# A change to a kernel

A Trainium2 kernel in raw Bass. Each change is traced through the code before it is run; then its result is given, and at the end why.

## The inputs

The reference program's inputs, by name, type and shape:

~~~text
x: float32 [8, 256, 256]
ctx_2048: float32 [8, 64, 256]
itok_Sx4_0_63: int32 [256, 4]
L0_xattn_desc_router: float32 [64, 256]
L0_xattn_W_q: float32 [256, 256]
L0_xattn_b_q: float32 [256]
L0_ffn_router_w: float32 [16, 256]
L0_ffn_e_bias: float32 [16]
L0_ffn_gate_up_proj: float32 [16, 192, 256]
L0_ffn_down_proj: float32 [16, 256, 96]
L0_ffn_shared_gate_w: float32 [96, 256]
L0_ffn_shared_up_w: float32 [96, 256]
L0_ffn_shared_down_w: float32 [256, 96]
L1_xattn_context_lens: int32 [1]
L1_xattn_Wq: float32 [256, 256]
L1_xattn_bq: float32 [256]
L1_xattn_gq: float32 [256]
L1_xattn_Wk: float32 [256, 256]
L1_xattn_bk: float32 [256]
L1_xattn_gk: float32 [256]
L1_xattn_Wv: float32 [256, 256]
L1_xattn_bv: float32 [256]
L1_xattn_Wk_img: float32 [256, 256]
L1_xattn_bk_img: float32 [256]
L1_xattn_gk_img: float32 [256]
L1_xattn_Wv_img: float32 [256, 256]
L1_xattn_bv_img: float32 [256]
L1_xattn_Wo: float32 [256, 256]
L1_xattn_bo: float32 [256]
L1_ffn_w_gate: float32 [8, 256]
L1_ffn_w1: float32 [8, 704, 256]
L1_ffn_w2: float32 [8, 256, 704]
L1_ffn_w3: float32 [8, 704, 256]
~~~

## The kernel

This version passes the check below. Parts that the changes do not touch are left out, as marked.

~~~python
import math
from contextlib import ExitStack
import numpy as np
import concourse.bass as bass
from concourse import mybir
F32 = mybir.dt.float32
BF16 = mybir.dt.bfloat16
F32R = mybir.dt.float32r
I32 = mybir.dt.int32
ALU = mybir.AluOpType
ACT = mybir.ActivationFunctionType
AX = mybir.AxisListType
P = 128
B, S, D = 8, 256, 256
KD = D // P
NT = B * S // P
TB = S // P
NK = 64
TOPK_SETS = 4
E0, I0 = 16, 96
C0 = E0 * I0 // P + 1
E1, I1 = 8, 704
C1 = -(-I1 // P)
H, HD = 16, 16
NEG = -3.0e38
FOUND = 3.0e38
ROUND = 12582912.0
Q_IN = 128
Q_OUT = 65536.0
HALF1 = I1 // 2
W13 = 2 * I1
WE = KD * W13 + C1 * D
TOP1 = 2
NBLK = (TOP1 * NT * P - E1) // P + E1
NSRC = TOP1 * NT
COLS = NBLK + NBLK % 2
BATCH = 4
HALF = H // 4 * NK
def exp_coefficients(degree=8):
    z = np.linspace(-1, 0, 4001)
    c = np.polynomial.chebyshev.Chebyshev.fit(z, np.exp(z), degree, domain=[-1, 0])
    return [float(v) for v in c.convert(kind=np.polynomial.Polynomial).coef]
def program(nc, x_in, ctx_in, ctxT_in, itok_in, descT_in, wq0_in, bq0_in, rw0_in, ebias_in,
            gu0_in, dn0_in, wq1_in, bq1_in, gq1_in, wk1_in, bk1_in, gk1_in, wv1_in, bv1_in,
            wo1_in, bo1_in, wg1_in, wexp_in, out_rows):
    with ExitStack() as st:
        def sb(name, shape, dt=F32):
            return st.enter_context(nc.sbuf_tensor(name, shape, dt))
        def sem(name):
            return st.enter_context(nc.semaphore(name))
        x_sb = sb("x_sb", [P, NT, D])
        late = 5 * WE
        GU0 = 2 * E0 * I0 + 2 * I0
        def parts_over(*places):
            with ExitStack() as scope:
                found, at = [], 0
                for name, first, columns in places:
                    if first > at:
                        scope.enter_context(nc.sbuf_tensor(f"before_{name}", [P, first - at], F32))
                    found.append(scope.enter_context(nc.sbuf_tensor(name, [P, columns], F32R)))
                    at = first + columns
            return found
        xn_high_mem, = parts_over(("xn_high", 0, KD * NT * P))
        xmem = sb("xmem", [P, NT * D])
        xn_low_mem, dn_high_mem, h_low_mem, gu_high_mem, gu_low_mem, dn_low_mem, h_high_mem = parts_over(
            ("xn_low", 0, KD * NT * P), ("dn_high", 5120, C0 * D), ("h_low", 12800, 2 * 512),
            ("gu_high", 13888, KD * GU0), ("gu_low", late, KD * GU0), ("dn_low", late + KD * GU0, C0 * D),
            ("h_high", late + KD * GU0 + C0 * D + 2048, 2 * 512))
        wexp = sb("wexp", [P, E1 * WE])
        onehot_mem, placed_mem = parts_over(("onehot", 2176, 2 * BATCH * P), ("placed", 3200, 2 * BATCH * 3 * COLS))
        arena = sb("arena", [P, 4224])
        def view(tensor, first, *shape):
            v = tensor[:, first:first + int(np.prod(shape))]
            names = "abcd"[:len(shape)]
            if len(shape) > 1:
                v = v.rearrange(f"p ({' '.join(names)}) -> p {' '.join(names)}",
                                **dict(zip(names[:-1], shape)))
            return v
        xnT = view(xmem, 0, KD, NT * P)
        xr = view(xmem, 0, NT, D)
        ctxT = view(wexp, 0, KD, B, 2, NK)
        wkv = view(wexp, 2048, KD, 2, D)
        ksq = view(wexp, 3072, KD, B * NK)
        kvar = view(wexp, 4096, B * NK // P)
        krst = view(wexp, 4100, B * NK // P)
        kdiag = view(wexp, 4608, B * NK // P, P)
        bv_row = wexp[0:1, 5120:5120 + D]
# ... lines 88 to 99 left out
        gu_high = view(gu_high_mem, 0, KD, GU0)
        gu_low = view(gu_low_mem, 0, KD, GU0)
        dn0 = view(wexp, late + KD * GU0, C0, D)
        dn_high = view(dn_high_mem, 0, C0, D)
        dn_low = view(dn_low_mem, 0, C0, D)
        xn_high = view(xn_high_mem, 0, KD, NT * P)
        xn_full = view(wexp, 0, KD, NT * P)
        xn_low = view(xn_low_mem, 0, KD, NT * P)
        sg0 = view(wexp, late + KD * GU0 + C0 * D, 2, 512)
        hm0 = view(wexp, late + KD * GU0 + C0 * D + 1024, 2, 512)
        h_high = view(h_high_mem, 0, 2, 512)
        h_low = view(h_low_mem, 0, 2, 512)
        last = 7 * WE
        kbd = view(wexp, last, 2, KD * HALF)
        pT = view(wexp, last + 2048, 2, 8, P)
# ... lines 115 to 138 left out
        key = view(arena, 1280, NT, E1)
        zz = view(arena, 1408, NT, E1)
        po = view(arena, 1536, NT, E1)
        keep = view(arena, 1664, NT, E1)
        slot = view(arena, 1792, NT, E1)
        cum = view(arena, 1920, 2, NT, E1)
        xt1 = view(arena, 0, 2, KD, P)
        sg1 = view(arena, 512, I1)
        h1 = view(arena, 1216, I1)
        hT = view(arena, 2176, C1, P)
        xg = view(arena, 2944, 2, D)
        yb = view(arena, 3456, 2, D)
        onehot = view(onehot_mem, 0, 2, BATCH, P)
        placed = view(placed_mem, 0, 2, BATCH, 3 * COLS)
        incolumn = view(arena, 0, 2, BATCH, COLS)
        ident = sb("ident", [P, P])
        identb = sb("identb", [P, P], BF16)
        ones = sb("ones", [P, P])
# ... lines 157 to 172 left out
        ebias = sb("ebias", [P, E0])
        wq1 = sb("wq1", [P, KD, D])
        wo1 = sb("wo1", [P, KD, D])
        vecs = sb("vecs", [P, 4, KD])
        gg = sb("gg", [P, KD])
        wg1 = sb("wg1", [P, KD, E1])
        kT = sb("kT", [P, KD, B * NK])
        vbd = sb("vbd", [P, B, H // 2, 2 * HD])
        ssel = sb("ssel", [P, KD, 2 * HD])
        srep0 = sb("srep0", [P, P])
        hmask = sb("hmask", [P, H // 2])
        gmask = sb("gmask", [P, H // 4])
        pmask = sb("pmask", [P, 2])
# ... lines 186 to 203 left out
        blk_i = sb("blk_i", [P, NBLK], I32)
        m1 = sb("m1", [P, NT])
        ps = st.enter_context(nc.psum_tensor("ps", [P, 8 * 512], F32))
        def bank(i, n=1):
            return ps[:, 512 * i:512 * (i + n)]
# ... lines 209 to 216 left out
        blk_ready, counted, fill_done, gg_ready = sem("blk_ready"), sem("counted"), sem("fill_done"), sem("gg_ready")
# ... lines 218 to 227 left out
        d_added, d_columns, d_down, d_hT = sem("d_added"), sem("d_columns"), sem("d_down"), sem("d_hT")
        d_hidden, d_logits, d_max, d_onehot = sem("d_hidden"), sem("d_logits"), sem("d_max"), sem("d_onehot")
        d_placed, d_silu, d_step, d_turned = sem("d_placed"), sem("d_silu"), sem("d_step"), sem("d_turned")
        d_up, d_values, d_xt, d_xturned = sem("d_up"), sem("d_values"), sem("d_xt"), sem("d_xturned")
        d_y = sem("d_y")
        dve_const = sem("dve_const")
        in_bo, in_ctx, in_exp0, in_exp7 = sem("in_bo"), sem("in_ctx"), sem("in_exp0"), sem("in_exp7")
# ... lines 235 to 239 left out
        ln_stats, ln_turned, ln_var = sem("ln_stats"), sem("ln_turned"), sem("ln_var")
        pool_fill, pool_slot, pool_step = sem("pool_fill"), sem("pool_slot"), sem("pool_step")
        s_mask, sel_done = sem("s_mask"), sem("sel_done")
        v_psum, v_ready = sem("v_psum"), sem("v_ready")
        x_new = sem("x_new")
        xr_rows, xr_shift = sem("xr_rows"), sem("xr_shift")
        xn_rows = nc.dram_tensor("xn_rows", ((NT + 1) * P, D), F32, kind="Internal").ap()
        xg_in = [sem("xg_in0"), sem("xg_in1")]
        XA, XB, XC = NT, NT + NT // 2, 2 * NT + NT // 2
        NG = NT // 4
        def each(eng, n, lead, step, body):
            for i in range(lead):
                body(i, i)
            with eng.Fori(0, (n - lead) // step) as turn:
                for j in range(step):
                    body(turn * step + (lead + j), lead + j)
        block = st.enter_context(nc.Block())
        @block.sync
        def _(sp):
            x_v = x_in.rearrange("b (j p) d -> p (b j) d", p=P)
            half = 2 * TB
            rows_v = out_rows.rearrange("(t p) d -> p t d", p=P)
            sp.dma_start(x_sb[:, 0:half, :], x_v[:, 0:half, :]).then_inc(in_x0, 16)
            sp.dma_start(x_sb[:, half:NT, :], x_v[:, half:NT, :]).then_inc(in_x1, 16)
            sp.dma_start(wq0, wq0_in.rearrange("(k p) n -> p k n", p=P)).then_inc(in_set0, 16)
            sp.dma_start(descT, descT_in.rearrange("(k p) n -> p k n", p=P)).then_inc(in_set0, 16)
            sp.dma_start(bq0[:, :], bq0_in).then_inc(in_set0, 16)
            sp.dma_start(itok[:, :, :], itok_in.rearrange("(j p) k -> p j k", p=P)).then_inc(in_itok, 16)
            sp.dma_start(ctx_sb, ctx_in.rearrange("b n d -> n b d")).then_inc(in_ctx, 16)
            for k in range(KD):
                for m, src in enumerate((wk1_in, wv1_in)):
                    sp.dma_start(wkv[:, k, m, :], src[k * P:(k + 1) * P, :]).then_inc(in_kv, 16)
                for r in range(2):
                    sp.dma_start(ctxT[:, k, :, r, :], ctxT_in[k * P:(k + 1) * P, :].rearrange(
                        "p (b n) -> p b n", b=B)).then_inc(in_kv, 16)
            for m, src in enumerate((bq1_in, gq1_in, bk1_in, gk1_in)):
                sp.dma_start(vecs[:, m, :], src).then_inc(in_kv, 16)
            sp.dma_start(bv_row, bv1_in.unsqueeze(0)).then_inc(in_kv, 16)
            sp.dma_start(rw0[:, :, :], rw0_in.rearrange("(k p) n -> p k n", p=P)).then_inc(in_rest, 16)
            sp.dma_start(ebias[:, :], ebias_in.partition_broadcast(P)).then_inc(in_rest, 16)
            for k in range(KD):
                sp.dma_start(gu0[:, k, :], gu0_in[k * P:(k + 1) * P, :]).then_inc(in_ffn0, 16)
            sp.dma_start(dn0, dn0_in).then_inc(in_ffn0, 16)
            sp.dma_start(wq1[:, :, :], wq1_in.rearrange("(k p) n -> p k n", p=P)).then_inc(in_rest, 16)
            sp.dma_start(wo1[:, :, :], wo1_in.rearrange("(k p) n -> p k n", p=P)).then_inc(in_rest, 16)
            sp.dma_start(wg1[:, :, :], wg1_in.rearrange("(k p) n -> p k n", p=P)).then_inc(in_rest, 16)
            xn_v = xn_rows.rearrange("(t p) d -> p t d", p=P)
            sp.wait_ge(pool_fill, 1)
            sp.dma_start(xn_v[:, NT, :], filler).then_inc(fill_done, 16)
            sp.dma_start(rows_v[:, NT, :], filler).then_inc(rest_done, 16)
            sp.wait_ge(b_down, 4 * C0)
            sp.dma_start(bo_rows, bo1_in.partition_broadcast(P)).then_inc(in_bo, 16)
            for e in range(7):
                sp.dma_start(wexp[:, e * WE:(e + 1) * WE], wexp_in[:, e, :]).then_inc(in_exp0, 16)
            sp.wait_ge(x_new, XC)
            sp.dma_start(wexp[:, last:last + WE], wexp_in[:, 7, :]).then_inc(in_exp7, 16)
            sp.dma_start(rows_v[:, 0:NT, :], x_sb[:, :, :]).then_inc(res_done, 16)
            for q in range(NT // 4):
                sp.wait_ge(xr_rows, 4 * (q + 1))
                sp.dma_start(xn_v[:, 4 * q:4 * (q + 1), :], xr[:, 4 * q:4 * (q + 1), :]).then_inc(xn_stored, 16)
            sp.wait_ge(rest_done, 16)
            sp.wait_ge(fill_done, 16)
            sp.wait_ge(res_done, 16)
            sp.wait_ge(xn_stored, 16 * NT // 4)
            sp.wait_ge(d_added, 16 * NBLK)
        @block.gpsimd
        def _(pool):
            pool.memset(ident[:, :], 0.0).then_inc(pool_step, 1)
            pool.memset(ones[:, :], 1.0).then_inc(pool_step, 1)
            pool.memset(hmask[:, :], 1.0).then_inc(pool_step, 1)
            pool.memset(mhalf[:, :], -0.5).then_inc(pool_step, 1)
            pool.iota(iota[:, :], [[1, P]], base=0, channel_multiplier=0,
                      allow_small_or_imprecise_dtypes=True).then_inc(pool_step, 1)
            pool.wait_ge(pool_step, 5)
            pool.affine_select(out=ident[:, :], in_=ident[:, :], compare_op=ALU.not_equal, fill=1.0,
# ... lines 315 to 325 left out
            pool.iota(token[:, :], [[P, NT]], base=-NT * P, channel_multiplier=1,
                      allow_small_or_imprecise_dtypes=True).then_inc(pool_slot, 1)
            pool.iota(norow[:, :], [[0, 1]], base=NT * P, channel_multiplier=1,
                      allow_small_or_imprecise_dtypes=True).then_inc(pool_slot, 1)
            pool.iota(blkno[:, :], [[1, COLS]], base=0, channel_multiplier=0,
                      allow_small_or_imprecise_dtypes=True).then_inc(pool_slot, 1)
# ... lines 332 to 340 left out
            def power_of(norm, b):
                pool.wait_ge(ln_var, norm * B + b + 1)
                pool.tensor_tensor(rstd[:, bass.ds(b * TB, TB)], ve[:, bass.ds(b * TB, TB)],
                                   mhalf[:, 0:1].broadcast_to([P, TB]), ALU.pow).then_inc(ln_rstd, 1)
            def power(norm):
                each(pool, B, 0, 2, lambda b, k: power_of(norm, b))
# ... lines 347 to 350 left out
            for part in range(3):
                pool.wait_ge(pool_step, 10 + part)
                pool.affine_select(out=v, in_=v, compare_op=ALU.not_equal, fill=1.0, base=-32 * part,
                                   pattern=[[-1, E0], [0, I0]], channel_multiplier=1).then_inc(pool_step, 1)
            for k in range(KD):
                pool.wait_ge(w_high, k + 1)
                pool.tensor_tensor(gu_low[:, k, :], gu0[:, k, :], gu_high[:, k, :].bitcast(F32),
                                   ALU.subtract).then_inc(w_low, 1)
            pool.wait_ge(k_var, 1)
            pool.tensor_tensor(krst, kvar, mhalf[:, 0:1].broadcast_to([P, B * NK // P]), ALU.pow).then_inc(k_pow, 1)
            power(1)
            def low_rows(b):
                pool.wait_ge(b_routed, b + 1)
                pair = slice(b * S, (b + 1) * S)
                pool.tensor_tensor(xn_low[:, :, pair], xn_full[:, :, pair], xn_high[:, :, pair].bitcast(F32),
                                   ALU.subtract).then_inc(b_low, 1)
            for b in range(2):
                low_rows(b)
            pool.wait_ge(w_high, KD + 1)
            pool.tensor_tensor(dn_low, dn0, dn_high.bitcast(F32), ALU.subtract).then_inc(w_low, 1)
            for b in range(2, B):
                low_rows(b)
            power(2)
            def diagonal(b, k):
                if k >= 2:
                    pool.wait_ge(c_scores, (b - 1) * TB)
                for m in range(KD):
                    pool.tensor_tensor(
                        kbd[:, k % 2, m * HALF:(m + 1) * HALF].rearrange("p (h n) -> p h n", h=H // 4),
                        kT[:, m:m + 1, bass.ds(b * NK, NK)].broadcast_to([P, H // 4, NK]),
                        gmask[:, :].unsqueeze(2).broadcast_to([P, H // 4, NK]),
                        ALU.mult).then_inc(c_kbd, 1)
            pool.wait_ge(g_mask, 1)
            pool.wait_ge(x_new, XB)
            pool.wait_ge(k_scaled, KD)
            for b in range(2):
                diagonal(b, b)
            pool.wait_ge(in_bo, 16)
            def add_bias(b, k):
                pool.wait_ge(ln_rows, 2 * B + b + 1)
                o = x_sb[:, bass.ds(b * TB, TB), :]
                pool.tensor_tensor(o, o, bo_rows.unsqueeze(1).broadcast_to([P, TB, D]), ALU.add).then_inc(c_biased, 1)
# ... lines 393 to 405 left out
                def over(a):
                    return a[:, :, :].bitcast(F32).rearrange("p w t -> p (w t)")[:, n * BATCH:(n + 1) * BATCH].unsqueeze(
                        2).broadcast_to([P, BATCH, COLS])
# ... lines 409 to 414 left out
            def fetch(i):
                if i >= 2:
                    pool.wait_ge(d_xturned, i - 1)
                pool.indirect_dma_start(
                    out=xg[:, i % 2, :], out_offset=None, in_=xn_rows,
                    in_offset=bass.IndirectOffsetOnAxis(ap=slot_row[:, i:i + 1], axis=0)).then_inc(xg_in[i % 2], 16)
            def add_rows(i):
                pool.wait_ge(d_y, i + 1)
                if i:
                    pool.wait_ge(d_added, 16 * i)
                pool.indirect_dma_start(
                    out=out_rows, out_offset=bass.IndirectOffsetOnAxis(ap=slot_row[:, i:i + 1], axis=0),
                    in_=yb[:, i % 2, :], in_offset=None, compute_op=ALU.add).then_inc(d_added, 16)
# ... lines 428 to 439 left out
        def _(act):
            def copy_batch(norm, b, k):
                act.wait_ge(ln_turned, norm * B + b + 1)
                act.activation(xnT[:, :, bass.ds(b * S, S)],
                               bank(bank_of[norm] or k % 2).rearrange("p (k n) -> p k n", k=KD),
                               ACT.Copy).then_inc(ln_copied, 1)
            def copy_rows(norm):
                each(act, B, 0, 2, lambda b, k: copy_batch(norm, b, k))
# ... lines 448 to 466 left out
            for q in range(NT // 4):
                act.wait_ge(a_turned, q + 1)
                act.activation(wT[:, q * 512:(q + 1) * 512], bank(4 + q % 2)[0:NK, :], ACT.Copy).then_inc(a_wT, 1)
            act.activation(dn_high, dn0, ACT.Copy).then_inc(w_high, 1)
            def copy_parts(b, k):
                act.wait_ge(ln_turned, B + b + 1)
                rows = bank(k % 2).rearrange("p (k n) -> p k n", k=KD)
                act.activation(xn_full[:, :, bass.ds(b * S, S)], rows, ACT.Copy)
                act.activation(xn_high[:, :, bass.ds(b * S, S)], rows, ACT.Copy).then_inc(ln_copied, 1)
            each(act, B, 0, 2, copy_parts)
            act.wait_ge(b_routed, B)
            act.activation(sc0, bank(3)[:, 0:NT * E0].rearrange("p (t e) -> p t e", t=NT), ACT.Sigmoid).then_inc(b_sig, 1)
            for g in range(4):
                act.wait_ge(b_turned, g + 1)
                act.activation(cT[:, g * 512:(g + 1) * 512], bank(4 + g % 2).bitcast(BF16)[0:96, 0:512],
                               ACT.Copy).then_inc(b_cT, 1)
            def silu_group(g, k):
                for c in range(C0):
                    i, rows = g * C0 + c, P if c < C0 - 1 else I0
                    act.wait_ge(b_up, i + 1)
                    if k or c >= 2:
                        act.wait_ge(b_prod, i if c == 0 else i - 1)
                    act.activation(sg0[0:rows, c % 2, :], bank(c % 2)[0:rows, :], ACT.Silu).then_inc(b_silu, 1)
                    if k and c in (9, 11):
                        copy_batch(2, g * 2 - 2 + (c - 9) // 2, 0)
            each(act, NG, 1, 1, silu_group)
            act.wait_ge(in_rest, 16 * 5)
            def queries(b, k):
                act.wait_ge(c_q, b + 1)
                if k >= 2:
                    act.wait_ge(c_ssq, b - 1)
                for m in range(KD):
                    act.activation(sqT[:, k % 2, m, :], bank(2 + k % 2)[:, m * S:(m + 1) * S], ACT.Square,
                                   bias=vecs[:, 0, m:m + 1]).then_inc(c_sq, 1)
                    act.activation(xnT[:, m, bass.ds(b * S, S)], bank(2 + k % 2)[:, m * S:(m + 1) * S],
                                   ACT.Identity, bias=vecs[:, 0, m:m + 1]).then_inc(c_qT, 1)
# ... lines 503 to 509 left out
            def pick_tile(t, k):
                if k >= 2:
                    act.wait_ge(c_scores, t - 1)
                act.activation(qt[:, k % 2, :, :], xnT[:, :, bass.ds(t * P, P)], ACT.Copy).then_inc(c_qt, 1)
            def exp_scores(t, k):
                act.wait_ge(c_shift, t + 1)
                if k == 0:
                    act.wait_ge(c_rq, 1)
                if k >= 1:
                    act.wait_ge(c_turned, t)
                act.activation(probs, shift, ACT.Exp, scale=rq[:, bass.ds(t, 1)]).then_inc(c_probs, 1)
            def copy_probs(t, k):
                act.wait_ge(c_turned, t + 1)
                if k >= 2:
                    act.wait_ge(c_pv, t - 1)
                act.activation(pT[:, k % 2, :, :], bank(2, 2).rearrange("p (c n) -> p c n", c=8),
                               ACT.Copy).then_inc(c_pT, 1)
            def copy_values(t):
                act.wait_ge(c_pv, t + 1)
                if t:
                    act.wait_ge(c_att, t)
                act.activation(attU, bank(4)[:, 0:D], ACT.Copy).then_inc(c_attU, 1)
            act.wait_ge(c_qT, B * KD)
            pick_tile(0, 0)
# ... lines 534 to 544 left out
            copy_batch(3, B - 1, 1)
            act.wait_ge(d_logits, 1)
            act.wait_ge(xr_shift, 1)
            with act.Fori(0, NT) as t:
                act.activation(xr[:, t, 0:D], x_sb[:, t, :], ACT.Identity, bias=nmr[:, bass.ds(t, 1)],
                               scale=rstd[:, bass.ds(t, 1)]).then_inc(xr_rows, 1)
            def copy_slot_rows(i, k):
                act.wait_ge(d_xturned, i + 1)
                act.activation(xt1[:, k % 2, :, :], bank(7)[:, 0:D].rearrange("p (k n) -> p k n", k=KD),
                               ACT.Copy).then_inc(d_xt, 1)
            def block_act(i, k, more=True):
                act.wait_ge(d_up, i + 1)
                if k:
                    act.wait_ge(d_hidden, i)
                act.activation(sg1.rearrange("p (a n) -> p a n", a=2),
                               bank(0, 2).rearrange("p (a n) -> p a n", a=2)[:, :, 0:HALF1],
                               ACT.Silu).then_inc(d_silu, 1)
                if more:
                    copy_slot_rows(i + 1, k + 1)
                act.wait_ge(d_turned, i + 1)
                act.activation(hT[:, 0:C1 - 1, :], bank(4, 2)[:, 0:(C1 - 1) * P].rearrange("p (c n) -> p c n", n=P),
                               ACT.Copy).then_inc(d_hT, 1)
                act.activation(hT[0:64, C1 - 1, :], bank(4, 2)[0:64, (C1 - 1) * P:C1 * P], ACT.Copy).then_inc(d_hT, 1)
            copy_slot_rows(0, 0)
            each(act, NBLK - 1, 2, 2, block_act)
            block_act(NBLK - 1, 2, False)
        @block.tensor
        def _(pe):
            def turn_rows(norm, b, k):
# ... lines 574 to 647 left out
            def route(b):
                pe.wait_ge(ln_copied, B + b + 1)
                for t in range(b * TB, (b + 1) * TB):
                    for k in range(KD):
                        mm = pe.matmul(bank(3)[:, t * E0:(t + 1) * E0], xn_full[:, k, t * P:(t + 1) * P], rw0[:, k, :],
                                       start=(k == 0), stop=(k == KD - 1))
                mm.then_inc(b_routed, 1)
# ... lines 655 to 666 left out
            def in_parts(out, high, low, rows_high, rows_low, start, stop):
                pe.matmul(out, high, rows_high, start=start, stop=False, skip_group_check=True)
                pe.matmul(out, high, rows_low, start=False, stop=False, skip_group_check=True)
                return pe.matmul(out, low, rows_high, start=False, stop=stop, skip_group_check=True)
# ... lines 671 to 721 left out
            def queries(b, k):
                pe.wait_ge(ln_copied, 2 * B + b + 1)
                if k >= 2:
                    pe.wait_ge(c_qT, (b - 1) * KD)
                for m in range(KD):
                    for h in range(KD):
                        mm = pe.matmul(bank(2 + k % 2)[:, m * S:(m + 1) * S], wq1[:, h, m * P:(m + 1) * P],
                                       xnT[:, h, bass.ds(b * S, S)], start=(h == 0), stop=(h == KD - 1))
                mm.then_inc(c_q, 1)
            def squares(b, k):
                pe.wait_ge(c_sq, b * KD + KD)
                for j in range(TB):
                    for m in range(KD):
                        mm = pe.matmul(bank(7)[:, bass.ds(b * TB + j, 1)], sqT[:, k % 2, m, j * P:(j + 1) * P],
                                       ones[:, 0:1], start=(m == 0), stop=(m == KD - 1))
                mm.then_inc(c_ssq, 1)
            def queries_squares(b, k):
                queries(b, k)
                if k == 1:
                    pe.wait_ge(x_new, XB)
                if k >= 1:
                    squares(b - 1, k - 1)
# ... lines 744 to 764 left out
            def turn_probs(t, k):
                pe.wait_ge(c_probs, t + 1)
                if k:
                    pe.wait_ge(c_pT, t)
                for c in range(8):
                    mm = pe.transpose(bank(2, 2)[:, c * P:(c + 1) * P], probs[:, c * P:(c + 1) * P], ident[:, :])
                mm.then_inc(c_turned, 1)
# ... lines 772 to 790 left out
            def spread_recs(t):
                pe.wait_ge(c_rec, t + 1)
                if t == 0:
                    pe.wait_ge(rep_done, 2 * KD)
                for m in range(KD):
                    mm = pe.matmul(bank(5)[:, m * P:(m + 1) * P], srep1 if m else srep0[:, :], rec1, start=True, stop=True)
                mm.then_inc(c_spread, 1)
            def project(t, k):
                pe.wait_ge(c_att, t + 1)
                if k:
                    pe.wait_ge(x_new, t + XB)
                for m in range(KD):
                    mm = pe.matmul(bank(6)[:, 0:D], attT[:, m * P:(m + 1) * P], wo1[:, m, :], start=(m == 0), stop=(m == KD - 1))
                mm.then_inc(c_proj, 1)
# ... lines 805 to 834 left out
            pe.matmul(bank(5)[:, 0:NT * E1], ones[:, :], keep.rearrange("p t e -> p (t e)"),
                      start=True, stop=True).then_inc(counted, 1)
            for n in range(NSRC):
                if n % BATCH == 0:
# ... lines 839 to 844 left out
            def turn_slots(i, k):
                pe.wait_ge(xg_in[k % 2], ((i // 2) * 16 if isinstance(i, int) else (i - k % 2) * 8) + 16)
                if k:
                    pe.wait_ge(d_xt, i)
                for h in range(KD):
                    mm = pe.transpose(bank(7)[:, h * P:(h + 1) * P], xg[:, k % 2, h * P:(h + 1) * P], ident[:, :])
                mm.then_inc(d_xturned, 1)
            def up1(i, k, expert):
                pe.wait_ge(d_xt, i + 1)
                if k:
                    pe.wait_ge(d_hidden, i)
                for part in range(2):
                    for half in range(2):
                        for h in range(KD):
                            col = h * W13 + part * I1 + half * HALF1
                            mm = pe.matmul(bank(2 * part + half)[:, 0:HALF1], xt1[:, k % 2, h, :],
                                           wexp[:, bass.ds(expert + col, HALF1)], start=(h == 0), stop=(h == KD - 1))
                mm.then_inc(d_up, 1)
            def turn_hidden(i, k):
                pe.wait_ge(d_hidden, i + 1)
                if k:
                    pe.wait_ge(d_hT, i * 2)
                for c in range(C1):
                    n = min(P, I1 - c * P)
                    mm = pe.transpose(bank(4, 2)[0:n, c * P:(c + 1) * P], h1[:, c * P:c * P + n], ident[:, :])
                mm.then_inc(d_turned, 1)
            def down1(i, k, expert):
                pe.wait_ge(d_hT, i * 2 + 2)
                if k:
                    pe.wait_ge(d_y, i)
                for c in range(C1):
                    n = min(P, I1 - c * P)
                    mm = pe.matmul(bank(6)[:, 0:D], hT[0:n, c, :], wexp[0:n, bass.ds(expert + (KD * W13 + c * D), D)],
                                   start=(c == 0), stop=(c == C1 - 1))
                mm.then_inc(d_down, 1)
            def expert_of(i):
                at = blk_i[0:1, i:i + 1] if isinstance(i, int) else blk_i[0:1, bass.ds(i, 1)]
                return pe.value_load(at, min_val=0, max_val=(E1 - 1) * WE)
            def block_pe(i, k, more=True):
                up1(i, k, expert_of(i))
                if k:
                    down1(i - 1, k - 1, expert_of(i - 1))
                if more:
                    turn_slots(i + 1, k + 1)
                turn_hidden(i, k)
            pe.wait_ge(in_exp0, 16 * 7)
            pe.wait_ge(in_exp7, 16)
            turn_slots(0, 0)
            pe.wait_ge(blk_ready, 1)
            each(pe, NBLK - 1, 2, 2, block_pe)
            block_pe(NBLK - 1, 2, False)
            down1(NBLK - 1, 2, expert_of(NBLK - 1))
        @block.vector
        def _(dve):
            def stats(norm, b):
                dve.memset(carrier[:, :], 0.0)
                for j in range(TB):
                    dve.bn_stats(st6[:, j, :], x_sb[:, b * TB + j, :]).then_inc(ln_stats, 1)
                dve.wait_ge(ln_stats, (norm * B + b) * TB + TB)
                dve.memset(carrier[:, :], 0.0)
# ... lines 905 to 925 left out
            def first_norm(b, k):
                if k == 2:
                    dve.wait_ge(in_x1, 16)
                stats(0, b)
                if k >= 1:
                    rows_of(0, b - 1, k - 1)
# ... lines 932 to 977 left out
            def mix_values(b, k):
                dve.wait_ge(v_psum, b + 1)
                o = vbd[:, b, :, :].rearrange("p a (r n) -> p a r n", r=2)
                half = pmask[:, :].unsqueeze(1)
                dve.tensor_tensor(o, bank(4 + k % 2)[:, 0:D].rearrange("p (a r n) -> p a r n", a=8, r=2),
                                  half.unsqueeze(3).broadcast_to([P, 8, 2, HD]), ALU.mult).then_inc(v_ready, 1)
# ... lines 984 to 993 left out
            def weigh_sets(t, k):
                dve.wait_ge(a_exp, t + 1)
                dve.wait_ge(a_picked, t + 1)
                dve.scalar_tensor_tensor(out=ms[:, t, :], in0=picked[:, t, :], scalar=1.0e38, in1=ex[:, t, :],
                                         op0=ALU.is_gt, op1=ALU.mult, accum_out=sums[:, bass.ds(t, 1)]).then_inc(a_wts, 1)
# ... lines 999 to 1061 left out
            def add_ffn0(g):
                dve.wait_ge(b_down, g * C0 + C0)
                for j in range(2):
                    t = g * 4 + j * 2
                    o = x_sb[:, bass.ds(t, 2), :].rearrange("p t d -> p (t d)")
                    dve.tensor_tensor(o, o, bank(6 + j), ALU.add).then_inc(x_new, 1)
# ... lines 1068 to 1102 left out
            def maxima(t):
                dve.wait_ge(c_scores, t + 1)
                dve.tensor_reduce(mx1[:, :], bank(0, 2).rearrange("p (h n) -> p h n", h=H), AX.X,
                                  ALU.max).then_inc(c_max, 1)
            def centre(t):
                dve.wait_ge(c_max, t + 1)
                if t:
                    dve.wait_ge(c_probs, t)
                dve.tensor_tensor(shift.rearrange("p (h n) -> p h n", h=H),
                                  bank(0, 2).rearrange("p (h n) -> p h n", h=H),
                                  mx1[:, :].unsqueeze(2).broadcast_to([P, H, NK]), ALU.subtract).then_inc(c_shift, 1)
            def invert_sums(t):
                dve.wait_ge(c_pv, t + 1)
                dve.reciprocal(rec1, bank(5)[:, D:D + P]).then_inc(c_rec, 1)
            def divide(t):
                dve.wait_ge(c_spread, t + 1)
                dve.wait_ge(c_attU, t + 1)
                if t:
                    dve.wait_ge(c_proj, t)
                dve.tensor_tensor(attT, attU, bank(5)[:, 0:D], ALU.mult).then_inc(c_att, 1)
            def add_att(t, k):
                dve.wait_ge(c_proj, t + 1)
                dve.tensor_tensor(x_sb[:, t, :], x_sb[:, t, :], bank(6)[:, 0:D], ALU.add).then_inc(x_new, 1)
# ... lines 1126 to 1145 left out
            def step(instruction):
                instruction.then_inc(d_step, 1)
                done[0] += 1
                dve.wait_ge(d_step, done[0])
            def over_experts(a):
                return a.unsqueeze(2).broadcast_to([P, NT, E1])
# ... lines 1152 to 1224 left out
                def over(a, width):
                    return a[:, :, :].rearrange("p w t -> p (w t)")[:, n * BATCH:(n + 1) * BATCH].unsqueeze(
                        2).broadcast_to([P, BATCH, width])
# ... lines 1228 to 1233 left out
            dve.wait_ge(d_placed, NSRC // BATCH)
            dve.tensor_scalar(slot_row[:, :], bank(6)[:, 0:NBLK], norow[:, 0:1], None, ALU.add).then_inc(slots_known, 1)
            step(dve.tensor_copy(slot_w[:, :], bank(6)[:, COLS:COLS + NBLK]))
            dve.tensor_tensor(slot_w[:, :], slot_w[:, :], bank(6)[:, 2 * COLS:2 * COLS + NBLK], ALU.add).then_inc(slots_known, 1)
            step(dve.tensor_scalar(blk[:, :], blkno[:, 0:NBLK], upto[:, 0:1], None, ALU.is_ge))
            for e in range(1, E1 - 1):
                step(dve.scalar_tensor_tensor(out=blk[:, :], in0=blkno[:, 0:NBLK], scalar=upto[:, e:e + 1], in1=blk[:, :],
                                              op0=ALU.is_ge, op1=ALU.add))
            dve.tensor_scalar(blk_i[:, :], blk[:, :], float(WE), None, ALU.mult).then_inc(blk_ready, 1)
            dve.wait_ge(slots_known, 2)
            def weighted(i, k):
                dve.wait_ge(d_down, i + 1)
                if k >= 2:
                    dve.wait_ge(d_added, (i - 1) * 16)
                dve.tensor_scalar(yb[:, k % 2, :], bank(6)[:, 0:D], slot_w[:, bass.ds(i, 1)], None,
                                  ALU.mult).then_inc(d_y, 1)
            def block_dve(i, k):
                dve.wait_ge(d_silu, i + 1)
                if k:
                    dve.wait_ge(d_turned, i)
                dve.tensor_tensor(h1.rearrange("p (a n) -> p a n", a=2),
                                  sg1.rearrange("p (a n) -> p a n", a=2),
                                  bank(2, 2).rearrange("p (a n) -> p a n", a=2)[:, :, 0:HALF1],
                                  ALU.mult).then_inc(d_hidden, 1)
                if k:
                    weighted(i - 1, k - 1)
            each(dve, NBLK - 1, 4, 2, block_dve)
            block_dve(NBLK - 1, 4)
            weighted(NBLK - 1, 4)
def kernel(**inputs):
    import concourse.bacc as _bacc
    from concourse.bass_utils import run_bass_kernel_spmd as _run
    g = {name: np.asarray(a) for name, a in inputs.items()}
    gu, dn = g["L0_ffn_gate_up_proj"], g["L0_ffn_down_proj"]
    chunks = E0 * I0 // P
    gate = gu[:, 0:I0, :].reshape(chunks, P, D)
    up = gu[:, I0:2 * I0, :].reshape(chunks, P, D)
    gu0 = np.concatenate([np.stack([gate, up], 1).reshape(2 * E0 * I0, D),
                          g["L0_ffn_shared_gate_w"], g["L0_ffn_shared_up_w"]], 0).T
    dn0 = np.zeros((P, C0, D), dn.dtype)
    dn0[:, 0:chunks] = dn.transpose(0, 2, 1).reshape(chunks, P, D).transpose(1, 0, 2)
    dn0[0:I0, chunks] = g["L0_ffn_shared_down_w"].T
    w1, w2, w3 = g["L1_ffn_w1"], g["L1_ffn_w2"], g["L1_ffn_w3"]
    wexp = np.zeros((P, E1, WE), w1.dtype)
    for e in range(E1):
        for k in range(KD):
            wexp[:, e, k * W13:k * W13 + I1] = w1[e].T[k * P:(k + 1) * P]
            wexp[:, e, k * W13 + I1:(k + 1) * W13] = w3[e].T[k * P:(k + 1) * P]
        for c in range(C1):
            n = min(P, I1 - c * P)
            wexp[0:n, e, KD * W13 + c * D:KD * W13 + (c + 1) * D] = w2[e].T[c * P:c * P + n]
    def columns(vector):
        return vector.reshape(KD, P).T
    arrays = {
        "x": g["x"], "ctx": g["ctx_2048"], "ctxT": g["ctx_2048"].reshape(B * NK, D).T,
        "itok": g["itok_Sx4_0_63"], "descT": g["L0_xattn_desc_router"].T, "wq0": g["L0_xattn_W_q"],
        "bq0": columns(g["L0_xattn_b_q"]), "rw0": g["L0_ffn_router_w"].T, "ebias": g["L0_ffn_e_bias"],
        "gu0": gu0, "dn0": dn0, "wq1": g["L1_xattn_Wq"], "bq1": columns(g["L1_xattn_bq"]),
        "gq1": columns(g["L1_xattn_gq"]), "wk1": g["L1_xattn_Wk_img"], "bk1": columns(g["L1_xattn_bk_img"]),
        "gk1": columns(g["L1_xattn_gk_img"]), "wv1": g["L1_xattn_Wv_img"], "bv1": g["L1_xattn_bv_img"],
        "wo1": g["L1_xattn_Wo"], "bo1": g["L1_xattn_bo"], "wg1": g["L1_ffn_w_gate"].T, "wexp": wexp,
    }
    nc = _bacc.Bacc("TRN2", target_bir_lowering=False, num_devices=1)
    feed, args = {}, []
    for name, a in arrays.items():
        a = np.ascontiguousarray(a)
        feed[f"in_{name}"] = a
        args.append(nc.dram_tensor(f"in_{name}", a.shape, mybir.dt.from_np(a.dtype), kind="ExternalInput").ap())
    args.append(nc.dram_tensor("out_rows", ((NT + 1) * P, D), F32, kind="ExternalOutput").ap())
    program(nc, *args)
    return _run(nc, [feed], core_ids=[0]).results[0]["out_rows"][0:NT * P].reshape(B, S, D)
~~~

## The check

Each version is built for the chip and then run in the instruction-level simulator with its race detector on. The run must end, and the outputs must be finite and agree with the reference within bounds. A version can fail by a data race, a semaphore race, a deadlock, NaN or inf, wrong values, a read of memory that it has not written, or a refusal by the build. The simulator fills memory that was never written with NaN and refuses most reads of bytes that still belong to an earlier tile. The race detector takes semaphore waits and drains, with what follows from them, as order. Queue order serves between TensorE's matmuls and transposes, except in the row-tile case below; on another engine it does not order a compute instruction's write after an earlier compute instruction's read, whatever the distance. It also counts as data races, when nothing orders them, two engines on one PSUM bank and 32-partition quadrant, reads included; two matmuls from different row tiles of one tiling mode into one bank and quadrant; and two Pool instructions in which different Q7 cores both read or both write the same 16 partitions, the cores being counted from each operand's start partition. A wait on an engine's compute instruction covers its earlier compute instructions. Most reads of SBUF or PSUM bytes last written under another tensor's name are refused, padding included.

## Change 1, to the kernel above

~~~diff
--- before.py
+++ after.py
@@ -36,6 +36,9 @@
 COLS = NBLK + NBLK % 2
 BATCH = 4
 HALF = H // 4 * NK
+PART = 512
+NPART = E1 * WE // PART
+U1 = KD * W13
 def exp_coefficients(degree=8):
     z = np.linspace(-1, 0, 4001)
     c = np.polynomial.chebyshev.Chebyshev.fit(z, np.exp(z), degree, domain=[-1, 0])
@@ -48,7 +51,6 @@
             return st.enter_context(nc.sbuf_tensor(name, shape, dt))
         def sem(name):
             return st.enter_context(nc.semaphore(name))
-        x_sb = sb("x_sb", [P, NT, D])
         late = 5 * WE
         GU0 = 2 * E0 * I0 + 2 * I0
         def parts_over(*places):
@@ -60,14 +62,19 @@
                     found.append(scope.enter_context(nc.sbuf_tensor(name, [P, columns], F32R)))
                     at = first + columns
             return found
+        up_low_mem, down_low_mem = parts_over(("up_low", 0, 2 * U1), ("down_low", 2 * U1, 5 * 2 * D))
+        x_sb = sb("x_sb", [P, NT, D])
         xn_high_mem, = parts_over(("xn_high", 0, KD * NT * P))
         xmem = sb("xmem", [P, NT * D])
-        xn_low_mem, dn_high_mem, h_low_mem, gu_high_mem, gu_low_mem, dn_low_mem, h_high_mem = parts_over(
-            ("xn_low", 0, KD * NT * P), ("dn_high", 5120, C0 * D), ("h_low", 12800, 2 * 512),
-            ("gu_high", 13888, KD * GU0), ("gu_low", late, KD * GU0), ("dn_low", late + KD * GU0, C0 * D),
+        w_hi, = parts_over(("w_hi", 0, E1 * WE))
+        xn_low_mem, dn_high_mem, part_hi_mem, part_lo_mem, h_low_mem, gu_high_mem, gu_low_mem, dn_low_mem, h_high_mem = parts_over(
+            ("xn_low", 0, KD * NT * P), ("dn_high", 5120, C0 * D), ("part_hi", 10496, 2 * PART),
+            ("part_lo", 11520, 2 * PART), ("h_low", 12800, 2 * 512), ("gu_high", 13888, KD * GU0), ("gu_low", late, KD * GU0), ("dn_low", late + KD * GU0, C0 * D),
             ("h_high", late + KD * GU0 + C0 * D + 2048, 2 * 512))
         wexp = sb("wexp", [P, E1 * WE])
         onehot_mem, placed_mem = parts_over(("onehot", 2176, 2 * BATCH * P), ("placed", 3200, 2 * BATCH * 3 * COLS))
+        x_high_mem, x_low_mem, hT_high_mem, hT_low_mem = parts_over(
+            ("x_high", 0, 2 * KD * P), ("x_low", 512, 2 * KD * P), ("hT_high", 2432, C1 * P), ("hT_low", 3200, C1 * P))
         arena = sb("arena", [P, 4224])
         def view(tensor, first, *shape):
             v = tensor[:, first:first + int(np.prod(shape))]
@@ -78,6 +85,8 @@
             return v
         xnT = view(xmem, 0, KD, NT * P)
         xr = view(xmem, 0, NT, D)
+        kT_mem = sb("kT", [P, KD * B * NK])
+        kT = view(kT_mem, 0, KD, B * NK)
         ctxT = view(wexp, 0, KD, B, 2, NK)
         wkv = view(wexp, 2048, KD, 2, D)
         ksq = view(wexp, 3072, KD, B * NK)
@@ -105,6 +114,9 @@
         xn_high = view(xn_high_mem, 0, KD, NT * P)
         xn_full = view(wexp, 0, KD, NT * P)
         xn_low = view(xn_low_mem, 0, KD, NT * P)
+        part_w = view(wexp, 8448, 4, PART)
+        part_hi = view(part_hi_mem, 0, 2, PART)
+        part_lo = view(part_lo_mem, 0, 2, PART)
         sg0 = view(wexp, late + KD * GU0 + C0 * D, 2, 512)
         hm0 = view(wexp, late + KD * GU0 + C0 * D + 1024, 2, 512)
         h_high = view(h_high_mem, 0, 2, 512)
@@ -142,12 +154,16 @@
         keep = view(arena, 1664, NT, E1)
         slot = view(arena, 1792, NT, E1)
         cum = view(arena, 1920, 2, NT, E1)
-        xt1 = view(arena, 0, 2, KD, P)
-        sg1 = view(arena, 512, I1)
-        h1 = view(arena, 1216, I1)
-        hT = view(arena, 2176, C1, P)
-        xg = view(arena, 2944, 2, D)
-        yb = view(arena, 3456, 2, D)
+        x_high = view(x_high_mem, 0, 2, KD, P)
+        x_low = view(x_low_mem, 0, 2, KD, P)
+        sg1 = view(arena, 1024, I1)
+        h1 = view(arena, 1728, I1)
+        hT_high = view(hT_high_mem, 0, C1, P)
+        hT_low = view(hT_low_mem, 0, C1, P)
+        up_low = view(up_low_mem, 0, 2, U1)
+        down_low = view(down_low_mem, 0, 5 * 2, D)
+        xg = view(kT_mem, 0, 2, D)
+        yb = view(kT_mem, 512, 2, D)
         onehot = view(onehot_mem, 0, 2, BATCH, P)
         placed = view(placed_mem, 0, 2, BATCH, 3 * COLS)
         incolumn = view(arena, 0, 2, BATCH, COLS)
@@ -176,7 +192,6 @@
         vecs = sb("vecs", [P, 4, KD])
         gg = sb("gg", [P, KD])
         wg1 = sb("wg1", [P, KD, E1])
-        kT = sb("kT", [P, KD, B * NK])
         vbd = sb("vbd", [P, B, H // 2, 2 * HD])
         ssel = sb("ssel", [P, KD, 2 * HD])
         srep0 = sb("srep0", [P, P])
@@ -243,6 +258,13 @@
         v_psum, v_ready = sem("v_psum"), sem("v_ready")
         x_new = sem("x_new")
         xr_rows, xr_shift = sem("xr_rows"), sem("xr_shift")
+        p_hi, p_lo = sem("p_hi"), sem("p_lo")
+        p_in = [sem(f"p_in{n}") for n in range(4)]
+        hi_out, lo_out = [sem("hi_out0"), sem("hi_out1")], [sem("lo_out0"), sem("lo_out1")]
+        in_up, in_down, in_tail = [sem("in_up0"), sem("in_up1")], [sem("in_down0"), sem("in_down1")], sem("in_tail")
+        d_xhigh, d_hTlow = sem("d_xhigh"), sem("d_hTlow")
+        w_hi_rows = nc.dram_tensor("w_hi_rows", (P, E1 * WE), F32, kind="Internal").ap()
+        w_lo_rows = nc.dram_tensor("w_lo_rows", (P, E1 * WE), F32, kind="Internal").ap()
         xn_rows = nc.dram_tensor("xn_rows", ((NT + 1) * P, D), F32, kind="Internal").ap()
         xg_in = [sem("xg_in0"), sem("xg_in1")]
         XA, XB, XC = NT, NT + NT // 2, 2 * NT + NT // 2
@@ -287,12 +309,30 @@
             sp.wait_ge(pool_fill, 1)
             sp.dma_start(xn_v[:, NT, :], filler).then_inc(fill_done, 16)
             sp.dma_start(rows_v[:, NT, :], filler).then_inc(rest_done, 16)
+            w_flat = wexp_in.rearrange("p e c -> p (e c)")
+            def load_part(n):
+                if n >= 4:
+                    sp.wait_ge(p_lo, n - 3)
+                sp.dma_start(part_w[:, n % 4, :], w_flat[:, n * PART:(n + 1) * PART]).then_inc(p_in[n % 4], 16)
+            sp.wait_ge(x_new, XA)
+            for n in range(3):
+                load_part(n)
+            for n in range(NPART):
+                if n + 3 < NPART:
+                    load_part(n + 3)
+                sp.wait_ge(p_hi, n + 1)
+                sp.dma_start(w_hi_rows[:, n * PART:(n + 1) * PART], part_hi[:, n % 2, :].bitcast(F32)).then_inc(hi_out[n % 2], 16)
+                sp.wait_ge(p_lo, n + 1)
+                sp.dma_start(w_lo_rows[:, n * PART:(n + 1) * PART], part_lo[:, n % 2, :].bitcast(F32)).then_inc(lo_out[n % 2], 16)
             sp.wait_ge(b_down, 4 * C0)
+            for n in range(2):
+                sp.wait_ge(hi_out[n], 16 * (NPART // 2))
+                sp.wait_ge(lo_out[n], 16 * (NPART // 2))
             sp.dma_start(bo_rows, bo1_in.partition_broadcast(P)).then_inc(in_bo, 16)
             for e in range(7):
-                sp.dma_start(wexp[:, e * WE:(e + 1) * WE], wexp_in[:, e, :]).then_inc(in_exp0, 16)
+                sp.dma_start(w_hi[:, e * WE:(e + 1) * WE].bitcast(F32), w_hi_rows[:, e * WE:(e + 1) * WE]).then_inc(in_exp0, 16)
             sp.wait_ge(x_new, XC)
-            sp.dma_start(wexp[:, last:last + WE], wexp_in[:, 7, :]).then_inc(in_exp7, 16)
+            sp.dma_start(w_hi[:, last:last + WE].bitcast(F32), w_hi_rows[:, last:last + WE]).then_inc(in_exp7, 16)
             sp.dma_start(rows_v[:, 0:NT, :], x_sb[:, :, :]).then_inc(res_done, 16)
             for q in range(NT // 4):
                 sp.wait_ge(xr_rows, 4 * (q + 1))
@@ -301,6 +341,23 @@
             sp.wait_ge(fill_done, 16)
             sp.wait_ge(res_done, 16)
             sp.wait_ge(xn_stored, 16 * NT // 4)
+            def load_low(i, k):
+                expert = sp.value_load(blk_i[0:1, i:i + 1], min_val=0, max_val=(E1 - 1) * WE)
+                if k >= 2:
+                    sp.wait_ge(d_up, i - 1)
+                sp.dma_start(up_low[:, k % 2, :].bitcast(F32), w_lo_rows[:, bass.ds(expert, U1)]).then_inc(in_up[k % 2], 16)
+                if k >= 2:
+                    sp.wait_ge(d_down, i - 1)
+                sp.dma_start(down_low[:, 4 * (k % 2):4 * (k % 2) + 4, :].bitcast(F32), w_lo_rows[:, bass.ds(expert + U1, 4 * D)].rearrange(
+                    "p (c d) -> p c d", d=D)).then_inc(in_down[k % 2], 16)
+                if k >= 1:
+                    sp.wait_ge(d_down, i)
+                sp.dma_start(down_low[:, 8:10, :].bitcast(F32), w_lo_rows[:, bass.ds(expert + (U1 + 4 * D), 2 * D)].rearrange(
+                    "p (c d) -> p c d", d=D)).then_inc(in_tail, 16)
+            sp.wait_ge(blk_ready, 1)
+            sp.wait_ge(d_logits, 1)
+            for i in range(NBLK):
+                load_low(i, i)
             sp.wait_ge(d_added, 16 * NBLK)
         @block.gpsimd
         def _(pool):
@@ -370,7 +427,20 @@
             pool.tensor_tensor(dn_low, dn0, dn_high.bitcast(F32), ALU.subtract).then_inc(w_low, 1)
             for b in range(2, B):
                 low_rows(b)
-            power(2)
+            def low_part(n):
+                pool.wait_ge(p_hi, n + 1)
+                if n >= 2:
+                    pool.wait_ge(lo_out[n % 2], 16 * (n // 2))
+                pool.tensor_tensor(part_lo[:, n % 2, :], part_w[:, n % 4, :], part_hi[:, n % 2, :].bitcast(F32),
+                                   ALU.subtract).then_inc(p_lo, 1)
+            for g in range(NG):
+                for n in range(NPART // NG):
+                    low_part(g * (NPART // NG) + n)
+                if g:
+                    power_of(2, 2 * g - 2)
+                    power_of(2, 2 * g - 1)
+            power_of(2, B - 2)
+            power_of(2, B - 1)
             def diagonal(b, k):
                 if k >= 2:
                     pool.wait_ge(c_scores, (b - 1) * TB)
@@ -489,7 +559,16 @@
                     act.activation(sg0[0:rows, c % 2, :], bank(c % 2)[0:rows, :], ACT.Silu).then_inc(b_silu, 1)
                     if k and c in (9, 11):
                         copy_batch(2, g * 2 - 2 + (c - 9) // 2, 0)
-            each(act, NG, 1, 1, silu_group)
+                    for n in range(g * 17 + c + (c + 2) // 3, g * 17 + min(c + 1 + (c + 3) // 3, 17)):
+                        high_part(n)
+            def high_part(n):
+                act.wait_ge(p_in[n % 4], 16 * (n // 4 + 1))
+                if n >= 2:
+                    act.wait_ge(hi_out[n % 2], 16 * (n // 2))
+                    act.wait_ge(p_lo, n - 1)
+                act.activation(part_hi[:, n % 2, :], part_w[:, n % 4, :], ACT.Copy).then_inc(p_hi, 1)
+            for g in range(NG):
+                silu_group(g, g)
             act.wait_ge(in_rest, 16 * 5)
             def queries(b, k):
                 act.wait_ge(c_q, b + 1)
@@ -550,8 +629,8 @@
                                scale=rstd[:, bass.ds(t, 1)]).then_inc(xr_rows, 1)
             def copy_slot_rows(i, k):
                 act.wait_ge(d_xturned, i + 1)
-                act.activation(xt1[:, k % 2, :, :], bank(7)[:, 0:D].rearrange("p (k n) -> p k n", k=KD),
-                               ACT.Copy).then_inc(d_xt, 1)
+                act.activation(x_high[:, k % 2, :, :], bank(7)[:, 0:D].rearrange("p (k n) -> p k n", k=KD),
+                               ACT.Copy).then_inc(d_xhigh, 1)
             def block_act(i, k, more=True):
                 act.wait_ge(d_up, i + 1)
                 if k:
@@ -562,9 +641,12 @@
                 if more:
                     copy_slot_rows(i + 1, k + 1)
                 act.wait_ge(d_turned, i + 1)
-                act.activation(hT[:, 0:C1 - 1, :], bank(4, 2)[:, 0:(C1 - 1) * P].rearrange("p (c n) -> p c n", n=P),
+                if k:
+                    act.wait_ge(d_down, i)
+                act.activation(hT_high[:, 0:4, :], bank(4).rearrange("p (c n) -> p c n", n=P),
                                ACT.Copy).then_inc(d_hT, 1)
-                act.activation(hT[0:64, C1 - 1, :], bank(4, 2)[0:64, (C1 - 1) * P:C1 * P], ACT.Copy).then_inc(d_hT, 1)
+                act.activation(hT_high[:, 4, :], bank(5)[:, 0:P], ACT.Copy)
+                act.activation(hT_high[0:64, 5, :], bank(5)[0:64, P:2 * P], ACT.Copy).then_inc(d_hT, 1)
             copy_slot_rows(0, 0)
             each(act, NBLK - 1, 2, 2, block_act)
             block_act(NBLK - 1, 2, False)
@@ -853,29 +935,35 @@
                 pe.wait_ge(d_xt, i + 1)
                 if k:
                     pe.wait_ge(d_hidden, i)
+                pe.wait_ge(in_up[k % 2], ((i // 2) * 16 if isinstance(i, int) else (i - k % 2) * 8) + 16)
                 for part in range(2):
                     for half in range(2):
                         for h in range(KD):
                             col = h * W13 + part * I1 + half * HALF1
-                            mm = pe.matmul(bank(2 * part + half)[:, 0:HALF1], xt1[:, k % 2, h, :],
-                                           wexp[:, bass.ds(expert + col, HALF1)], start=(h == 0), stop=(h == KD - 1))
+                            mm = in_parts(bank(2 * part + half)[:, 0:HALF1], x_high[:, k % 2, h, :], x_low[:, k % 2, h, :],
+                                          w_hi[:, bass.ds(expert + col, HALF1)], up_low[:, k % 2, col:col + HALF1],
+                                          h == 0, h == KD - 1)
                 mm.then_inc(d_up, 1)
             def turn_hidden(i, k):
                 pe.wait_ge(d_hidden, i + 1)
                 if k:
-                    pe.wait_ge(d_hT, i * 2)
+                    pe.wait_ge(d_hTlow, i * 2)
                 for c in range(C1):
                     n = min(P, I1 - c * P)
                     mm = pe.transpose(bank(4, 2)[0:n, c * P:(c + 1) * P], h1[:, c * P:c * P + n], ident[:, :])
                 mm.then_inc(d_turned, 1)
             def down1(i, k, expert):
-                pe.wait_ge(d_hT, i * 2 + 2)
+                pe.wait_ge(d_hTlow, i * 2 + 2)
                 if k:
                     pe.wait_ge(d_y, i)
+                pe.wait_ge(in_down[k % 2], ((i // 2) * 16 if isinstance(i, int) else (i - k % 2) * 8) + 16)
                 for c in range(C1):
                     n = min(P, I1 - c * P)
-                    mm = pe.matmul(bank(6)[:, 0:D], hT[0:n, c, :], wexp[0:n, bass.ds(expert + (KD * W13 + c * D), D)],
-                                   start=(c == 0), stop=(c == C1 - 1))
+                    if c == 4:
+                        pe.wait_ge(in_tail, i * 16 + 16)
+                    mm = in_parts(bank(6)[:, 0:D], hT_high[0:n, c, :], hT_low[0:n, c, :],
+                                  w_hi[0:n, bass.ds(expert + (U1 + c * D), D)],
+                                  down_low[0:n, 4 * (k % 2) + c if c < 4 else 4 + c, :], c == 0, c == C1 - 1)
                 mm.then_inc(d_down, 1)
             def expert_of(i):
                 at = blk_i[0:1, i:i + 1] if isinstance(i, int) else blk_i[0:1, bass.ds(i, 1)]
@@ -1247,7 +1335,19 @@
                     dve.wait_ge(d_added, (i - 1) * 16)
                 dve.tensor_scalar(yb[:, k % 2, :], bank(6)[:, 0:D], slot_w[:, bass.ds(i, 1)], None,
                                   ALU.mult).then_inc(d_y, 1)
-            def block_dve(i, k):
+            def low_rows(i, k):
+                dve.wait_ge(d_xhigh, i + 1)
+                dve.tensor_tensor(x_low[:, k % 2, :, :], bank(7)[:, 0:D].rearrange("p (k n) -> p k n", k=KD),
+                                  x_high[:, k % 2, :, :].bitcast(F32), ALU.subtract).then_inc(d_xt, 1)
+            def low_hidden(i, k):
+                dve.wait_ge(d_hT, i * 2 + 1)
+                dve.tensor_tensor(hT_low[:, 0:4, :], bank(4).rearrange("p (c n) -> p c n", n=P),
+                                  hT_high[:, 0:4, :].bitcast(F32), ALU.subtract).then_inc(d_hTlow, 1)
+                dve.wait_ge(d_hT, i * 2 + 2)
+                dve.tensor_tensor(hT_low[:, 4, :], bank(5)[:, 0:P], hT_high[:, 4, :].bitcast(F32), ALU.subtract)
+                dve.tensor_tensor(hT_low[0:64, 5, :], bank(5)[0:64, P:2 * P], hT_high[0:64, 5, :].bitcast(F32),
+                                  ALU.subtract).then_inc(d_hTlow, 1)
+            def block_dve(i, k, more=True):
                 dve.wait_ge(d_silu, i + 1)
                 if k:
                     dve.wait_ge(d_turned, i)
@@ -1257,8 +1357,12 @@
                                   ALU.mult).then_inc(d_hidden, 1)
                 if k:
                     weighted(i - 1, k - 1)
+                if more:
+                    low_rows(i + 1, k + 1)
+                low_hidden(i, k)
+            low_rows(0, 0)
             each(dve, NBLK - 1, 4, 2, block_dve)
-            block_dve(NBLK - 1, 4)
+            block_dve(NBLK - 1, 4, False)
             weighted(NBLK - 1, 4)
 def kernel(**inputs):
     import concourse.bacc as _bacc
~~~

### Trace

1. Hunks, in diff order.
- Constants: PART=512, NPART=34816/512=68, U1=2816.
- `x_sb` moves behind a new overlay: `up_low` (5632 columns) and `down_low` (2560).
- New overlays: `w_hi`, `part_hi`, `part_lo` over `wexp`; `x_high`, `x_low`, `hT_high`, `hT_low` over `arena`.
- `kT` moves; `xg` and `yb` now lie in `kT_mem`. `part_w` is `wexp` 8448 to 10496. `sg1` and `h1` shift.
- New semaphores `p_in`, `p_hi`, `p_lo`, `hi_out`, `lo_out`, `in_up`, `in_down`, `in_tail`, `d_xhigh`, `d_hTlow`; two DRAM buffers.
- SP: splitting pipeline, `w_hi` loads, `load_low`.
- Pool: `power(2)` becomes 68 `low_part`s mixed with `power_of(2, ..)`.
- ACT: `high_part` inside `silu_group`, Fori replaced by an unrolled loop; split copies in blocks.
- PE: `in_parts` in `up1` and `down1`, new waits.
- DVE: `low_rows`, `low_hidden`.

2. Overlay sizes. `up_low` plus `down_low` is 8192 columns, exactly `x_sb` (16*256=4096) plus `xmem` (4096). In `wexp`, `dn_high` ends at 5120+13*256=8448, where `part_w` begins; `part_hi` ends at 11520 and `part_lo` at 12544, below `h_low` at 12800. In `arena`: `x_high` 0 to 512, `x_low` to 1024, `sg1` to 1728, `h1` to 2432, `hT_high` to 3200, `hT_low` to 3968. Nothing overlaps, and total space does not grow. Views in the left-out lines 88 to 99 and 115 to 138 cannot be judged.

3. Are `up_low` writes too early over `x_sb` and `xmem`? SP waits `res_done`, `xn_stored`, `blk_ready` and `d_logits` first. The stores and the ACT reads behind `xr_rows` are finished. Closed by `sp.wait_ge(xn_stored, 16 * NT // 4)` and the `d_logits` wait.

4. Do two DMAs in flight share a semaphore, which the Trainium skill on DMA completion warns against? `load_part(n)` waits `p_lo, n - 3`, so part n-4 is consumed before `p_in[n % 4]` is reused. `high_part(n)` waits `hi_out[n % 2]` at 16*(n//2), so store n-2 has landed before store n can be issued. For `in_up`, load i waits `d_up, i - 1`, which means block i-2 has consumed its slot. `in_down` and `in_tail` follow `d_down` likewise. One is in flight each time.

5. Block loop, i=0, 1 and a middle trip. `load_low(1)` issues its up part, then its tail waits `d_down, 1`. PE trip 1 runs `up1(1)` (in_up1 at 16), then `down1(0)` (in_down0 at 16, in_tail at 16), which gives `d_down` 1. At trip i, `up1(i)` needs the up load behind tail i-1, which waits `d_down, i - 1`; that came from `down1(i-2)` in trip i-1. No cycle. Last: i=38, k=2, parity 0, and `in_tail` is 39*16.

6. PSUM in blocks. DVE reads bank 7 after `d_xhigh`, so ACT has finished there. It reads bank 4 after `d_hT` 2i+1, while ACT is on bank 5, then bank 5 after 2i+2. PE reuses bank 7 after `d_xt` (now DVE's) and banks 4 and 5 after `d_hTlow, i * 2`. `hT_high` is rewritten after `d_down, i`, and `hT_low` follows through `d_hT`. Ordered.

7. Does ACT cover all 68 parts? For g, c runs 0 to 12 with ranges 0-1, 2, 3, 4-5, 6, 7, 8-9, 10, 11, 12-13, 14, 15, 16, plus 17g. That is 17 each, 68 in all. `high_part` is defined before the first call.

8. Group 0 pipeline. SP loads 0 to 2 and then, at n=0, load 3. ACT `high_part(0)` needs p_in0 at 16; Pool `low_part(0)` needs `p_hi` 1; SP stores both. Part 2 on ACT needs hi_out0 at 16 and `p_lo` 1. This flows for parts 0 to 16: in group 0, `if k and c in (9, 11)` is false and Pool's `if g:` is false.

9. Group 1: is the order of `copy_batch(2, ..)` on ACT compatible with `power_of(2, ..)` on Pool? Pool, at g=1, runs `low_part(17)` to `low_part(33)` and only then `power_of(2, 0)` and `power_of(2, 1)`. `low_part(n)` waits `p_hi, n + 1`, so `low_part(33)` needs `p_hi` 34.
ACT, at g=1, has issued parts 17 to 28 by the end of c=8. At c=9 it runs the SILU, then `copy_batch(2, g * 2 - 2 + (c - 9) // 2, 0)`, which is b=0, and only afterwards the loop with parts 29 and 30. So `p_hi` stands at 29 when `copy_batch` starts.

10. What does that `copy_batch` wait for? `act.wait_ge(ln_turned, norm * B + b + 1)` is `ln_turned` 17, the first turned batch of norm 2. ACT copies the turned bank to `xnT` with plain `ACT.Copy`, no scale, and `queries` multiplies `xnT` by `wq1` and adds a bias. The rows must therefore carry the reciprocal deviation before they are turned. For norm 2 that value is written by Pool's `power_of(2, 0)` into `rstd`, with `.then_inc(ln_rstd, 1)`. The bodies of `rows_of` and `turn_rows` are left out; the printed data flow still gives normalised rows no other source for `rstd`.

11. The cycle: ACT waits for `ln_turned` 17, which needs `ln_rstd` for norm 2, batch 0. Pool reaches it only after `low_part(33)`, and stops earlier, at `low_part(29)` waiting `p_hi` 30. The increment to 30 is `high_part(29)`, behind ACT's blocked copy. Could another engine supply `p_hi`? Only `high_part` increments it. Could Pool skip ahead? Its instructions stand in one queue; the Trainium skill calls the GpSimd queue strict FIFO. SP only feeds parts and breaks nothing. The old code had `power(2)` right after `low_rows`, with no wait on `p_hi` ahead of it, so this wait is new.

12. Remaining places. Rows of `w_hi` are read from DRAM after both `hi_out` and `lo_out` reach 544. The DMAs are F32 on both sides, so no cast is asked of the SP queue. `xg` and `yb` in `kT_mem` follow `slots_known`, after the last `diagonal`. None comes ahead of step 11.

13. Weighing. The cycle at group 1, c=9 holds on every schedule, given that norm-2 rows need `rstd`. ACT and Pool are forecast to wait on each other for ever, with SP, PE and DVE stalling behind. No earlier fault is seen in the printed lines, so the forecast is a hang.

Verdict before the run: it deadlocks (chance of passing: 6 in 100).

### Result

The version deadlocked.

~~~text
DeadlockException: Deadlock detected!
simulate(): machine quiescent with 17 timeline(s) still parked — deadlock:
  Core 0: ACT waits for PE, PE waits for DVE, DVE waits for PL, PL waits for ACT.
  The program has branches, so an instruction said to be still to come may never run.
  Core 0: ACT is stuck at I-2693 (EventSemaphore, just before kernel.py:559): b_up (Sem129) is 21 and must be >= 22. PE I-4011 (Matmult, kernel.py:752) adds 1 on each pass of its loop, and PE is stuck in that loop at I-4301; 12 more instructions would add to it.
  Core 0: PE is stuck at I-4301 (Matmult, kernel.py:750): b_hidden (Sem117) is 38 and must be >= 39. DVE I-7233 (TensorTensor, kernel.py:1175) adds 1 on each pass of its loop, and DVE is stuck in that loop at I-7398; 25 more instructions would add to it.
  Core 0: DVE is stuck at I-7398 (RegisterAlu, just before kernel.py:1006): ln_rstd (Sem204) 
~~~

## Trying a fix

Step 11 found this Pool-ACT cycle. The run meets it earlier: DVE stops on `ln_rstd` (numbers cut off), PE on `b_hidden` 38 of 39, ACT on `b_up` 21 of 22, group 1, c=8, with `p_hi` 28. Pool must issue `power_of` before needing later parts.

~~~diff
--- before.py
+++ after.py
@@ -437,7 +437,6 @@
                 for n in range(NPART // NG):
                     low_part(g * (NPART // NG) + n)
-                if g:
-                    power_of(2, 2 * g - 2)
-                    power_of(2, 2 * g - 1)
+                    if g and n in (7, 10):
+                        power_of(2, 2 * g - 2 + (n - 7) // 3)
             power_of(2, B - 2)
             power_of(2, B - 1)
~~~

Pool now reaches the first power after part 24 of group 1, needing `p_hi` 25, where ACT reached 28. While Pool waits for `ln_var`, ACT may run two parts further, enough for c=7. The second power follows part 27. The left-out places of the statistics and of the second batch's rows are the risk: too early a wait would stall ACT. Later block code has not yet run, so a hidden fault remains possible. Chance of passing: 72 in 100.

The patched version passed the check.

The pass confirms the cure, though not on a chip. `n in (7, 10)` only reorders Pool; the whole split stays. Both places need no more than the `p_hi` 28 that ACT had reached, a recounted value and not one that the message gives. That they are not too early rested on left-out lines; the pass bears it out. Given up: parts 25 and 28 and their like now wait behind `ln_var`. No other printed place needs mending.

## Why change 1 failed

The deciding rule comes from the Trainium skill's PSUM page: GpSimd's queue is strict FIFO, as are ScalarE's and VectorE's, so Pool cannot take `power_of` ahead of a `low_part` that waits. Before the change `power(2)` followed `low_rows`, and no wait on `p_hi` stood before it. On a chip (not run) the same in-order queues and semaphore waits would hang too.

The trace in hindsight. The trace's forecast of a hang was right. Step 9 decided it: `power_of(2, 0)` stands after `low_part(33)`, which needs `p_hi` 34.

Step 11 is false on where the ring closes. "ACT waits for `ln_turned` 17": it waits on `b_up`, one chunk earlier. "at `low_part(29)` waiting `p_hi` 30": recounted, likely `low_part(28)` and 29, since part 28 comes after c=8's Silu. For the same reason step 9's "So `p_hi` stands at 29 when `copy_batch` starts" describes a point that the run did not reach.

Step 13 is false in "The cycle at group 1, c=9", which is c=8, and in "PE and DVE stalling behind": both are links of the ring.

Step 10 rested on the left-out `rows_of` and `turn_rows`; DVE's wait on `ln_rstd` settles that dependence, and the patched version's pass agrees. Step 12's "after the last `diagonal`" rests on left-out lines too.

To carry over. When work that waits on another engine's later steps is put into an in-order queue ahead of an existing producer, find every wait on that producer, direct or through other engines, and check that none of the steps awaited stands behind one of those waits.
